# A change to a kernel

A Trainium2 kernel in Tile. Each change is traced through the code before it is run; then its result is given, and at the end why.

## The inputs

From the reference program:

~~~python
kernel_name = 'mk_xattn_seq_d2_seqx_r2_f949a3'
~~~

The reference program's inputs, by name, type and shape:

~~~text
x: float32 [8, 100, 640]
ctx_2048: float32 [8, 722, 1024]
fside_S_0: float32 [100]
L0_xattn_Wq: float32 [640, 640]
L0_xattn_Wk: float32 [640, 1024]
L0_xattn_Wv: float32 [640, 1024]
L0_xattn_Wk_ip: float32 [640, 1024]
L0_xattn_Wv_ip: float32 [640, 1024]
L0_xattn_Wo: float32 [640, 640]
L0_xattn_bo: float32 [640]
L1_xattn_Wq: float32 [640, 640]
L1_xattn_Wk: float32 [1024, 640]
L1_xattn_Wv: float32 [1024, 640]
L1_xattn_Wk_ip: float32 [1024, 640]
L1_xattn_Wv_ip: float32 [1024, 640]
L1_xattn_Wout: float32 [640, 640]
L1_xattn_bout: float32 [640]
~~~

## The kernel

This version passes the check below. Lines that stand in the diff are not repeated here, as marked.

~~~python
import math
from contextlib import ExitStack
import concourse.bass as bass
import concourse.tile as tile
from concourse import mybir
from concourse.masks import make_identity
from concourse._compat import with_exitstack
F32 = mybir.dt.float32
AF = mybir.ActivationFunctionType
ALU = mybir.AluOpType
AX = mybir.AxisListType
P = 128
B = 8
S = 100
C = 640
CC = 1024
NT = 77
NI = 645
NL = NI - 5 * P
NK = NI + NT
KA = 512
KB = NK - KA
H = 20
D = C // H
NC_ = C // P
NCC = CC // P
NTAIL = NL + NT
# ... lines 28 to 36 stand in the diff
    tc: tile.TileContext,
    x_t: bass.AP,
    ip_t: bass.AP,
    text_t: bass.AP,
    left_t: bass.AP,
    text_n: bass.AP,
    mask: bass.AP,
    bias: bass.AP,
    wq: list,
    wkt: list,
    wvt: list,
    wki: list,
    wvi: list,
    wo: list,
    out: bass.AP,
):
    nc = tc.nc
# ... lines 54 to 69 stand in the diff
    mask_sb = const.tile([S, 2], F32, tag="mask", name="mask_sb")
    nc.vector.memset(mask_sb[:, 0:1], 1.0)
    def load_rows(pool, src, n, tag, name, bufs):
        tiles = []
        for k in range(n):
            t = pool.tile([P, C], F32, tag=tag, name=f"{name}_{k}", bufs=bufs)
# ... lines 76 to 92 stand in the diff
        if evac_turn[0]:
            nc.scalar.copy(dst, src)
# ... lines 95 to 105 stand in the diff
        xt = fp.tile([P, B, NC_, S], F32, tag="x", name="xt")
        wq0 = []
        nc.sync.dma_start(xt, x_t)
        for k in range(NC_):
            wq0 += load_rows(fp, wq[0][k * P : (k + 1) * P, :], 1, "wq", f"wq0_{k}", NC_)
        text_sb, wkt0 = [], []
        for k in range(NCC):
            t = fp.tile([P, B * NT], F32, tag="text", name=f"text_{k}", bufs=NCC)
            nc.sync.dma_start(t, text_t[k])
            text_sb.append(t)
            wkt0 += load_rows(fp, wkt[0][k * P : (k + 1) * P, :], 1, "wt", f"wkt0_{k}", 12)
        left_sb = fp.tile([P, NCC, B * NL], F32, tag="left", name="left_sb")
        nc.sync.dma_start(left_sb, left_t)
        nc.sync.dma_start(bias_sb, bias.rearrange("l p c -> p l c"))
        nc.sync.dma_start(mask_sb[:, 1:2], mask)
        for c in range(NC_):
            ps = ps_f.tile([P, 1024], F32, tag="f", name=f"psq_{c}")
            for g in range(2):
                for k in range(NC_):
                    nc.tensor.matmul(
                        ps[:, g * 512 : g * 512 + 4 * S],
                        lhsT=wq0[k][:, c * P : (c + 1) * P],
                        rhs=xt[:, 4 * g : 4 * g + 4, k, :],
                        start=(k == 0),
                        stop=(k == NC_ - 1),
                    )
            t = fp.tile([P, B * S], F32, tag="q", name=f"q0_{c}", bufs=2)
            nc.scalar.activation(
                t.rearrange("p (g n) -> p g n", g=2),
                ps.rearrange("p (g n) -> p g n", g=2)[:, :, : 4 * S],
# ... lines 136 to 142 stand in the diff
                ps = ps_f.tile([P, 1024], F32, tag="f", name=f"pskt_{l}_{c}")
                for g in range(2):
                    for k in range(NCC):
                        nc.tensor.matmul(
                            ps[:, g * 512 : g * 512 + half],
                            lhsT=w[k][:, c * P : (c + 1) * P],
                            rhs=text_sb[k][:, g * half : (g + 1) * half],
                            start=(k == 0),
                            stop=(k == NCC - 1),
                        )
                t = fp.tile([P, C], F32, tag="ev", name=f"kt_{l}_{c}", bufs=3)
                evac(
                    t[:, : 2 * half].rearrange("p (g n) -> p g n", g=2),
                    ps.rearrange("p (g n) -> p g n", g=2)[:, :, :half],
                )
                nc.gpsimd.dma_start(kt_d[l][c], t[:, : 2 * half])
        def rows_by_weights(lhs, w, m, name, dst):
            ps = ps_f.tile([P, 1024], F32, tag="f", name=f"ps{name}")
            for g in range(2):
                for k in range(NCC):
                    nc.tensor.matmul(
                        ps[:m, g * 512 : g * 512 + 320],
                        lhsT=lhs[k],
                        rhs=w[k][:, g * 320 : (g + 1) * 320],
                        start=(k == 0),
                        stop=(k == NCC - 1),
                    )
            t = fp.tile([P, C], F32, tag="ev", name=name, bufs=3)
            evac(
                t[:m].rearrange("p (g n) -> p g n", g=2),
                ps.rearrange("p (g n) -> p g n", g=2)[:m, :, :320],
            )
            nc.gpsimd.dma_start(dst, t[:m])
        def text_v(l, w):
            for r in range(0, B * NT, P):
                m = min(P, B * NT - r)
                rows_by_weights([t[:, r : r + m] for t in text_sb], w, m, f"vt_{l}_{r}", vt_d[l][r : r + m, :])
        def left_v(l, w):
            rows_by_weights([left_sb[:, k, :] for k in range(NCC)], w, B * NL, f"vl_{l}", vl_d[l])
        def wt(src, name):
            return load_rows(fp, src, NCC, "wt", name, 12)
        with tc.manual_schedule(engines={mybir.EngineType.PE}):
            wvt0 = wt(wvt[0], "wvt0")
            text_k(0, wkt0)
            text_v(0, wvt0)
            wkt1 = wt(wkt[1], "wkt1")
            text_k(1, wkt1)
            wvt1 = wt(wvt[1], "wvt1")
# ... lines 191 to 207 stand in the diff
    one = ctx.enter_context(tc.tile_pool(name="one", bufs=1))
    ks, vs, qs_, vts, sems, texts, kt5 = {}, {}, {}, {}, {}, {}, {}
    group_of = {u: (g, us.index(u)) for g, us in enumerate(GROUPS) for u in us}
    hsg, resg = {}, {}
# ... lines 212 to 219 stand in the diff
        t = tpool.tile([NTAIL, C], F32, tag="vt", name=f"vt_{u}")
# ... lines 221 to 273 stand in the diff
            )
        st = stat.tile([S, 3], F32, tag="sst", name=f"sst_{u}", bufs=2)
        tp = one.tile([S, NT], F32, tag="tp", name=f"tp_{u}")
        nc.vector.tensor_reduce(st[:, 0:1], ps[:S, :NT], AX.X, ALU.max, negate=True)
        nc.scalar.activation(tp, ps[:S, :NT], AF.Exp, bias=st[:, 0:1], accum_out=st[:, 1:2])
        nc.vector.reciprocal(st[:, 2:3], st[:, 1:2])
# ... lines 280 to 322 stand in the diff
            r, ps[:, :cols].rearrange("p (b s) -> p b s", s=S), bias_sb[:, l, c : c + 1], r, ALU.add, ALU.add
        )
# ... lines 325 to 345 stand in the diff
        if part == 0:
            pr[u, c] = ppool.tile([S, 4, NK], F32, tag="p", name=f"p_{u}_{c}")
            stats[u, c] = stat.tile([S, 14, 4], F32, tag="st", name=f"st_{u}_{c}")
        sc = ps_sc.tile([P, 4, 512], F32, tag="sc", name=f"sc_{u}_{c}_{part}")
        for i in range(4):
            rows = slice(32 * i, 32 * i + 32)
            nc.tensor.matmul(
                sc[:S, i, : k1 - k0], lhsT=qs_[u][rows, c, :], rhs=ks[u, c][rows, k0:k1], start=True, stop=True
            )
        p, st, l = pr[u, c], stats[u, c], u // B
        n = min(k1, NI) - k0
        if l == 0:
            nc.vector.tensor_reduce(st[:, part, :], sc[:S, :, :n], AX.X, ALU.max, negate=True)
        for i in range(4):
            if l == 0:
                img, sign = sc[:S, i, :n], 1.0
            else:
                img, sign = p[:, i, k0 : k0 + n], -1.0
                nc.vector.tensor_tensor_reduce(
                    out=img, in0=sc[:S, i, :n], in1=sems[u][:, k0 : k0 + n], scale=-1.0, scalar=3.0e38,
                    op0=ALU.add, op1=ALU.min, accum_out=st[:, part, i : i + 1],
                )
            nc.scalar.activation(
                p[:, i, k0 : k0 + n], img, AF.Exp, bias=st[:, part, i : i + 1], scale=sign,
                accum_out=st[:, 3 + part, i : i + 1],
            )
        if part == 0:
            return
        nc.vector.tensor_reduce(st[:, 2, :], sc[:S, :, n:KB], AX.X, ALU.max, negate=True)
        for i in range(4):
            nc.scalar.activation(
                p[:, i, NI:], sc[:S, i, n:KB], AF.Exp, bias=st[:, 2, i : i + 1], accum_out=st[:, 5, i : i + 1]
            )
        lo, f, rz, mul = st[:, 6, :], st[:, 7:9, :], st[:, 9:11, :], st[:, 11:13, :]
        nc.vector.tensor_tensor(lo, st[:, 0, :], st[:, 1, :], ALU.min)
        nc.vector.tensor_tensor(f, lo.unsqueeze(1).to_broadcast([S, 2, 4]), st[:, 0:2, :], ALU.subtract)
        nc.scalar.activation(f, f, AF.Exp)
        nc.vector.tensor_tensor(st[:, 3:5, :], st[:, 3:5, :], f, ALU.mult)
        nc.vector.tensor_tensor(st[:, 4, :], st[:, 3, :], st[:, 4, :], ALU.add)
        nc.vector.reciprocal(rz, st[:, 4:6, :])
        nc.vector.scalar_tensor_tensor(
            mul, f, mask_sb[:, l : l + 1], rz[:, 0:1, :].to_broadcast([S, 2, 4]), ALU.mult, ALU.mult
        )
        for i in range(4):
            nc.gpsimd.tensor_scalar(p[:, i, :KA], p[:, i, :KA], mul[:, 0, i : i + 1], None, ALU.mult)
        nc.vector.tensor_tensor(
            p[:, :, KA:NI], p[:, :, KA:NI], mul[:, 1, :].unsqueeze(2).to_broadcast([S, 4, NI - KA]), ALU.mult
        )
        nc.vector.tensor_tensor(
            p[:, :, NI:], p[:, :, NI:], rz[:, 1, :].unsqueeze(2).to_broadcast([S, 4, NT]), ALU.mult
        )
    pts = {}
    def transposes(u, c, j):
        if j == 0:
            pts[u, c] = one.tile([P, 6, 4 * S], F32, tag="pt", name=f"pt_{u}_{c}")
        rows = P if j < 5 else NTAIL
        ps = ps_pt.tile([P, 512], F32, tag="pt", name=f"pspt_{u}_{c}_{j}")
        for i in range(4):
            nc.tensor.transpose(
                ps[:rows, i * S : (i + 1) * S], pr[u, c][:, i, j * P : j * P + rows], ident[:S, :S]
            )
        dst, src = pts[u, c][:rows, j, :], ps[:rows, : 4 * S]
        if j % 3 == 2:
            nc.scalar.copy(dst, src)
        else:
            nc.vector.tensor_copy(dst, src)
# ... lines 412 to 425 stand in the diff
                nc.tensor.matmul(
# ... lines 427 to 539 stand in the diff
        for c in range(NC_):
            out_piece(len(GROUPS) - 1, c)
def kernel(
    x, ctx_2048, fside_S_0,
    L0_xattn_Wq, L0_xattn_Wk, L0_xattn_Wv, L0_xattn_Wk_ip, L0_xattn_Wv_ip, L0_xattn_Wo, L0_xattn_bo,
    L1_xattn_Wq, L1_xattn_Wk, L1_xattn_Wv, L1_xattn_Wk_ip, L1_xattn_Wv_ip, L1_xattn_Wout, L1_xattn_bout,
):
    import numpy as np
    import concourse.bacc as bacc
    from concourse.bass_utils import run_bass_kernel_spmd
    cx = np.asarray(ctx_2048)
    nc = bacc.Bacc("TRN2", target_bir_lowering=False, num_devices=1)
    arrays = {}
    def given(name, a):
        a = np.ascontiguousarray(a)
        arrays[name] = a
        return nc.dram_tensor(name, a.shape, mybir.dt.from_np(a.dtype), kind="ExternalInput").ap()
    x_t = given("x_t", np.asarray(x).reshape(B, S, NC_, P).transpose(3, 0, 2, 1))
    ip_t = given("ip_t", cx[:, NT:].transpose(0, 2, 1).reshape(B, NCC, P, NI))
    text_t = given("text_t", cx[:, :NT].transpose(2, 0, 1).reshape(NCC, P, B * NT))
    left_t = given("left_t", cx[:, NT + 5 * P :].transpose(2, 0, 1).reshape(NCC, P, B * NL).transpose(1, 0, 2))
    text_n = given("text_n", cx[:, :NT])
    mask = given("mask", np.asarray(fside_S_0).reshape(S, 1))
    bias = given(
        "bias", np.stack([np.asarray(L0_xattn_bo), np.asarray(L1_xattn_bout)]).reshape(2, NC_, P).transpose(0, 2, 1)
    )
    w = []
    for name, first, second in (
        ("wq", L0_xattn_Wq, L1_xattn_Wq),
        ("wkt", L0_xattn_Wk, L1_xattn_Wk),
        ("wvt", L0_xattn_Wv, L1_xattn_Wv),
        ("wki", L0_xattn_Wk_ip, L1_xattn_Wk_ip),
        ("wvi", L0_xattn_Wv_ip, L1_xattn_Wv_ip),
        ("wo", L0_xattn_Wo, L1_xattn_Wout),
    ):
        w.append([given(f"{name}0", np.asarray(first).T), given(f"{name}1", np.asarray(second))])
    out = nc.dram_tensor("out_0", (B, P, NC_, S), F32, kind="ExternalOutput").ap()
    with tile.TileContext(nc) as tc:
        two_layer_xattn(tc, x_t, ip_t, text_t, left_t, text_n, mask, bias, *w, out)
    r = run_bass_kernel_spmd(nc, [arrays], core_ids=[0])
    got = r.results[0]["out_0"]
    return np.ascontiguousarray(got.transpose(0, 3, 2, 1).reshape(B, S, C))
~~~

## The check

Each version is built for the chip and then run in the instruction-level simulator with its race detector on. The run must end, and the outputs must be finite and agree with the reference within bounds. A version can fail by a data race, a semaphore race, a deadlock, NaN or inf, wrong values, a read of memory that it has not written, or a refusal by the build. The simulator fills memory that was never written with NaN and refuses most reads of bytes that still belong to an earlier tile. Tile gives a tile its slot at its first write; tiles of one tag take their slots in the order in which the code first writes them, while other ready work may be reordered; a deadlock over slots is found when the kernel is built.

## Change 1, to the kernel above

~~~diff
--- before.py
+++ after.py
@@ -28,9 +28,14 @@
 SCALE = 1.0 / math.sqrt(D)
 SEM_SCALE = 0.5
 NU = 2 * B
-G0 = 3 * P
-GCOLS = ((0, G0), (G0, C))
-GROUPS = [[0, 1, 2, 3], [4, 5, 6, 7], [8, 9, 10, 11], [12, 13, 14], [15]]
+HC = C // 2
+HK = NCC // 2
+NB = 5
+BLOCKS = [(j * P, (j + 1) * P if j < NB - 1 else NI) for j in range(NB)]
+NX = NI - (NB - 1) * P
+BIG = [(0, 256), (256, 512), (512, NI)]
+PAIRS = [(2 * i, 2 * i + 1) for i in range(NU // 2 - 1)]
+GROUPS = [list(p) for p in PAIRS] + [[NU - 2], [NU - 1]]
 @with_exitstack
 def two_layer_xattn(
     ctx: ExitStack,
@@ -54,16 +59,18 @@
     PSUM = bass.MemoryType.PSUM
     const = ctx.enter_context(tc.tile_pool(name="const", bufs=1))
     wpool = ctx.enter_context(tc.tile_pool(name="w", bufs=1))
-    cpool = ctx.enter_context(tc.tile_pool(name="ctx", bufs=16))
+    cpool = ctx.enter_context(tc.tile_pool(name="ctx", bufs=2))
     dram = ctx.enter_context(tc.tile_pool(name="scratch", bufs=1, space=bass.MemoryType.DRAM))
     kt_d = [[dram.tile([P, B * NT], F32, tag=f"kt{l}_{c}", name=f"kt_d{l}_{c}") for c in range(NC_)] for l in range(2)]
     vt_d = [dram.tile([B * NT, C], F32, tag=f"vt{l}", name=f"vt_d{l}") for l in range(2)]
     vl_d = [dram.tile([B * NL, C], F32, tag=f"vl{l}", name=f"vl_d{l}") for l in range(2)]
-    x1_d = [dram.tile([P, 4, NC_, S], F32, tag=f"x1_{g}", name=f"x1_d{g}") for g in range(2)]
+    x1_d = [dram.tile([P, 2, NC_, S], F32, tag=f"x1_{g}", name=f"x1_d{g}") for g in range(B // 2)]
     q_d = [
-        [dram.tile([P, B, S], F32, tag=f"q0_{c}", name=f"q_d0_{c}") for c in range(NC_)],
-        [[dram.tile([P, 4, S], F32, tag=f"q1_{g}_{c}", name=f"q_d1_{g}_{c}") for c in range(NC_)] for g in range(2)],
+        [dram.tile([P, 2, NC_, S], F32, tag=f"q{l}_{g}", name=f"q_d{l}_{g}") for g in range(B // 2)] for l in range(2)
     ]
+    k_d = [dram.tile([P, NC_, NI], F32, tag=f"k_{u}", name=f"k_d{u}") for u in range(NU)]
+    v_d = [dram.tile([NB * P, C], F32, tag=f"v_{u}", name=f"v_d{u}") for u in range(NU)]
+    g_d = [dram.tile([NT, NI], F32, tag=f"g_{b}", name=f"g_d{b}") for b in range(B)]
     ident = const.tile([P, P], F32, tag="ident", name="ident")
     make_identity(nc, ident)
     bias_sb = const.tile([P, 2, NC_], F32, tag="bias", name="bias_sb")
@@ -76,17 +83,6 @@
             nc.sync.dma_start(t, src[k * P : (k + 1) * P, :])
             tiles.append(t)
         return tiles
-    def load_cols(src, n0, n1, tag, name):
-        t = wpool.tile([P, NCC, n1 - n0], F32, tag=tag, name=name)
-        nc.sync.dma_start(t, src.rearrange("(k p) n -> p k n", p=P)[:, :, n0:n1])
-        return t
-    def load_ctx(u):
-        tiles = []
-        for k in range(NCC):
-            t = cpool.tile([P, NI], F32, tag="ctx", name=f"ctx_{u}_{k}")
-            nc.sync.dma_start(t, ip_t[u % B, k])
-            tiles.append(t)
-        return tiles
     evac_turn = [0]
     def evac(dst, src):
         evac_turn[0] ^= 1
@@ -95,11 +91,41 @@
         else:
             nc.vector.tensor_copy(dst, src)
     W = {}
-    ctxs = {}
-    def load_wv(l, g):
-        W["v", g] = load_cols(wvi[l], *GCOLS[g], f"wv{g}", f"wvi{l}_{g}")
-    def load_wk(l, c):
-        W["k", c] = load_cols(wki[l], c * P, (c + 1) * P, f"wk{c}", f"wki{l}_{c}")
+    def load_quarters(kind, src, n):
+        rows = src.rearrange("(k p) n -> p k n", p=P)
+        for i in range(2):
+            for j in range(2):
+                load_quarter(kind, rows, n, i, j)
+    def load_quarter(kind, rows, n, i, j):
+        t = wpool.tile([P, HK, n], F32, tag=f"w{kind}{i}{j}", name=f"w{kind}{i}{j}")
+        nc.sync.dma_start(t, rows[:, HK * i : HK * (i + 1), n * j : n * (j + 1)])
+        W[kind, f"b{i + 1}{j + 1}"] = t
+    def weight_sums(kind, n):
+        b11, b12, b21, b22 = (W[kind, f"b{x}"] for x in ("11", "12", "21", "22"))
+        t2, t3, t4 = (wpool.tile([P, HK, n], F32, tag=f"w{kind}t{x}", name=f"w{kind}t{x}") for x in (2, 3, 4))
+        nc.vector.tensor_tensor(t3, b22, b12, ALU.subtract)
+        nc.vector.tensor_tensor(b12, b12, b11, ALU.subtract)
+        nc.vector.tensor_tensor(t2, b22, b12, ALU.subtract)
+        nc.vector.tensor_tensor(t4, b21, t2, ALU.subtract)
+        W[kind, "t1"], W[kind, "t2"], W[kind, "t3"], W[kind, "t4"] = b12, t2, t3, t4
+    def load_wv(l):
+        load_quarters("v", wvi[l], HC)
+        weight_sums("v", HC)
+    def load_wk(l):
+        load_quarters("k", wki[l], 2 * P)
+        weight_sums("k", 2 * P)
+        W["k", 4] = wpool.tile([P, NCC, P], F32, tag="wk4", name=f"wk4_{l}")
+        nc.sync.dma_start(W["k", 4], wki[l].rearrange("(k p) n -> p k n", p=P)[:, :, 4 * P :])
+    def load_x(us, n0, n1):
+        n = n1 - n0
+        if len(us) == 2:
+            t = cpool.tile([P, 2, NCC, NX], F32, tag="x", name=f"x_{us[0]}_{n0}")
+            for i, u in enumerate(us):
+                nc.sync.dma_start(t[:, i, :, :n], ip_t[u % B].rearrange("k p n -> p k n")[:, :, n0:n1])
+        else:
+            t = cpool.tile([P, NCC, 2 * NX], F32, tag="x", name=f"x_{us[0]}_{n0}")
+            nc.sync.dma_start(t[:, :, :n], ip_t[us[0] % B].rearrange("k p n -> p k n")[:, :, n0:n1])
+        return t
     with ExitStack() as es:
         fp = es.enter_context(tc.tile_pool(name="first", bufs=1))
         ps_f = es.enter_context(tc.tile_pool(name="ps_first", bufs=3, space=PSUM))
@@ -136,7 +162,10 @@
                 AF.Copy,
                 scale=SCALE,
             )
-            nc.gpsimd.dma_start(q_d[0][c], t.rearrange("p (b s) -> p b s", s=S))
+            for g in range(B // 2):
+                nc.gpsimd.dma_start(
+                    q_d[0][g][:, :, c, :], t[:, 2 * g * S : 2 * (g + 1) * S].rearrange("p (b s) -> p b s", s=S)
+                )
         def text_k(l, w):
             half = B * NT // 2
             for c in range(NC_):
@@ -191,17 +220,15 @@
             text_v(1, wvt1)
             left_v(0, wt(wvi[0], "wl0"))
             left_v(1, wt(wvi[1], "wl1"))
-            load_wk(0, 0)
-            ctxs[0] = load_ctx(0)
-            load_wv(0, 0)
-            load_wv(0, 1)
-            for c in range(1, NC_):
-                load_wk(0, c)
+            load_wv(0)
+            load_wk(0)
     ps_sc = ctx.enter_context(tc.tile_pool(name="ps_sc", bufs=1, space=PSUM))
     ps_pt = ctx.enter_context(tc.tile_pool(name="ps_pt", bufs=2, space=PSUM))
     ps_pj = ctx.enter_context(tc.tile_pool(name="ps_pj", bufs=2, space=PSUM))
-    vpool = ctx.enter_context(tc.tile_pool(name="v", bufs=5))
-    kpool = ctx.enter_context(tc.tile_pool(name="k", bufs=3))
+    spool = ctx.enter_context(tc.tile_pool(name="sums", bufs=1))
+    opool = ctx.enter_context(tc.tile_pool(name="made", bufs=2))
+    kpool = ctx.enter_context(tc.tile_pool(name="k", bufs=2))
+    vpool = ctx.enter_context(tc.tile_pool(name="v", bufs=2))
     tpool = ctx.enter_context(tc.tile_pool(name="tail", bufs=2))
     ppool = ctx.enter_context(tc.tile_pool(name="p", bufs=2))
     stat = ctx.enter_context(tc.tile_pool(name="stat", bufs=3))
@@ -212,8 +239,7 @@
     def load_q(u):
         l, b = divmod(u, B)
         t = tpool.tile([P, NC_, S], F32, tag="q", name=f"q_{u}")
-        for c in range(NC_):
-            nc.sync.dma_start(t[:, c, :], q_d[0][c][:, b, :] if l == 0 else q_d[1][b // 4][c][:, b % 4, :])
+        nc.sync.dma_start(t, q_d[l][b // 2][:, b % 2])
         qs_[u] = t
     def load_vt(u):
         l, b = divmod(u, B)
@@ -221,53 +247,219 @@
         nc.sync.dma_start(t[:NL], vl_d[l][b * NL : (b + 1) * NL, :])
         nc.sync.dma_start(t[NL:], vt_d[l][b * NT : (b + 1) * NT, :])
         vts[u] = t
+    def load_k(u, c):
+        l, b = divmod(u, B)
+        t = kpool.tile([P, NK], F32, tag="k", name=f"k_{u}_{c}")
+        nc.sync.dma_start(t[:, :NI], k_d[u][:, c, :])
+        nc.sync.dma_start(t[:, NI:], kt_d[l][c][:, b * NT : (b + 1) * NT])
+        ks[u, c] = t
+    def load_v(u, c):
+        t = vpool.tile([P, NB, P], F32, tag="v", name=f"v_{u}_{c}")
+        nc.sync.dma_start(t, v_d[u].rearrange("(j p) n -> p j n", p=P)[:, :, c * P : (c + 1) * P])
+        vs[u, c] = t
     def load_sem(u):
         b = u % B
-        t = one.tile([NT, CC], F32, tag="textn", name=f"textn_{u}")
-        nc.sync.dma_start(t, text_n[b])
-        texts[u] = t
         t = one.tile([P, NC_, NT], F32, tag="kt5", name=f"kt5_{u}")
         for c in range(NC_):
             nc.sync.dma_start(t[:, c, :], kt_d[1][c][:, b * NT : (b + 1) * NT])
         kt5[u] = t
+    def load_g(u):
+        t = one.tile([NT, NI], F32, tag="g", name=f"g_{u}")
+        nc.sync.dma_start(t, g_d[u % B])
+        texts[u] = t
     def load_res(g):
         us = GROUPS[g]
         l, b = divmod(us[0], B)
-        t = one.tile([P, 4, NC_, S], F32, tag="res", name=f"res_{g}")
+        t = one.tile([P, 2, NC_, S], F32, tag="res", name=f"res_{g}")
         n = len(us)
         if l == 0:
             nc.sync.dma_start(t[:, :n], x_t[:, b : b + n])
         else:
-            nc.sync.dma_start(t[:, :n], x1_d[b // 4][:, b % 4 : b % 4 + n])
+            nc.sync.dma_start(t[:, :n], x1_d[b // 2][:, b % 2 : b % 2 + n])
         resg[g] = t
-    def v_piece(u, g, j):
-        n0, n1 = GCOLS[g]
-        n = n1 - n0
-        v = vpool.tile([P, n], F32, tag=f"v{g}", name=f"v{g}_{u}_{j}")
-        vs.setdefault((u, g), []).append(v)
-        ps = ps_pj.tile([P, 512], F32, tag="pj", name=f"psv_{u}_{g}_{j}")
-        for k in range(NCC):
-            nc.tensor.matmul(
-                ps[:, :n], lhsT=ctxs[u][k][:, j * P : (j + 1) * P], rhs=W["v", g][:, k, :],
-                start=(k == 0), stop=(k == NCC - 1),
-            )
-        nc.scalar.copy(v, ps[:, :n])
-    def k_tile(u, c):
-        l, b = divmod(u, B)
-        ks[u, c] = kpool.tile([P, NK], F32, tag="k", name=f"k_{u}_{c}")
-        nc.sync.dma_start(ks[u, c][:, NI:], kt_d[l][c][:, b * NT : (b + 1) * NT])
-    def k_piece(u, c, g):
-        n0, n1 = ((0, 323), (323, NI))[g]
-        ps = ps_pj.tile([P, 512], F32, tag="pj", name=f"psk_{u}_{c}_{g}")
-        for k in range(NCC):
-            nc.tensor.matmul(
-                ps[:, : n1 - n0], lhsT=W["k", c][:, k, :], rhs=ctxs[u][k][:, n0:n1],
-                start=(k == 0), stop=(k == NCC - 1),
-            )
-        nc.scalar.copy(ks[u, c][:, n0:n1], ps[:, : n1 - n0])
+    def product_ps(name):
+        return ps_pj.tile([P, 512], F32, tag="pj", name=name)
+    def seven(name, product, area):
+        c11, c12, c21, c22 = area
+        ps = {}
+        n = c11.free_size()
+        def flat(which):
+            a = ps[which][:, :n]
+            return a if len(c11.shape) == 2 else a.rearrange("p (r n) -> p r n", r=c11.shape[1])
+        def first():
+            ps["a"] = product_ps(f"{name}_a")
+            product(ps["a"], 1, False)
+            nc.scalar.copy(c11, flat("a"))
+        def sixth():
+            ps["b"] = product_ps(f"{name}_b")
+            product(ps["b"], 6, False)
+            nc.vector.tensor_tensor(c12, flat("b"), c11, ALU.add)
+        def second():
+            product(ps["a"], 2, True)
+            nc.scalar.copy(c11, flat("a"))
+        def seventh():
+            ps["c"] = product_ps(f"{name}_c")
+            product(ps["c"], 7, False)
+            nc.vector.tensor_tensor(c21, flat("c"), c12, ALU.add)
+        def fifth():
+            ps["d"] = product_ps(f"{name}_d")
+            product(ps["d"], 5, False)
+            nc.vector.tensor_tensor(c22, flat("d"), c21, ALU.add)
+        def fourth():
+            ps["e"] = product_ps(f"{name}_e")
+            product(ps["e"], 4, False)
+            nc.vector.tensor_tensor(c21, flat("e"), c21, ALU.add)
+        def third():
+            product(ps["d"], 3, True)
+            nc.vector.tensor_tensor(c12, flat("d"), c12, ALU.add)
+        return [first, sixth, second, seventh, fifth, fourth, third]
+    WHICH = {1: "b11", 2: "b21", 3: "b22", 4: "t4", 5: "t1", 6: "t2", 7: "t3"}
+    def pair_tasks(us):
+        l = us[0] // B
+        tasks, xs = [], {}
+        if l:
+            text = {}
+            def load_text():
+                text[0] = one.tile([P, NCC, 2 * NT], F32, tag="textt", name=f"textt_{us[0]}")
+                b = us[0] % B
+                nc.sync.dma_start(text[0], text_t.rearrange("k p n -> p k n")[:, :, b * NT : (b + 2) * NT])
+            tasks.append((0.0, load_text))
+        for j, (n0, n1) in enumerate(BLOCKS):
+            n = n1 - n0
+            sums, vo, ko = {}, {}, {}
+            def begin(j=j, n=n, sums=sums, vo=vo, ko=ko):
+                if j == 0:
+                    xs[0] = load_x(us, *BLOCKS[0])
+                if j + 1 < NB:
+                    xs[j + 1] = load_x(us, *BLOCKS[j + 1])
+                x = xs[j][:, :, :, :n]
+                t = spool.tile([P, 4, HK, NX], F32, tag="s", name=f"s_{us[0]}_{j}")
+                a11, a12, a21, a22 = (x[:, i, HK * h : HK * (h + 1)] for i in range(2) for h in range(2))
+                s1, s2, s3, s4 = (t[:, i, :, :n] for i in range(4))
+                nc.vector.tensor_tensor(s1, a21, a22, ALU.add)
+                nc.vector.tensor_tensor(s2, s1, a11, ALU.subtract)
+                nc.vector.tensor_tensor(s3, a11, a21, ALU.subtract)
+                nc.vector.tensor_tensor(s4, a12, s2, ALU.subtract)
+                sums.update({1: a11, 2: a12, 3: s4, 4: a22, 5: s1, 6: s2, 7: s3})
+                vo[0] = opool.tile([P, 2, C], F32, tag="vo", name=f"vo_{us[0]}_{j}")
+                ko[0] = opool.tile([P, 2, NC_, NX], F32, tag="ko", name=f"ko_{us[0]}_{j}")
+            def last_k(j=j, n=n, ko=ko):
+                ps = product_ps(f"psk4_{us[0]}_{j}")
+                for k in range(NCC):
+                    nc.tensor.matmul(
+                        ps[:, : 2 * n], lhsT=W["k", 4][:, k, :], rhs=xs[j][:, :, k, :n],
+                        start=(k == 0), stop=(k == NCC - 1),
+                    )
+                nc.scalar.copy(ko[0][:, :, 4, :n], ps[:, : 2 * n].rearrange("p (i n) -> p i n", i=2))
+            def text_by_image(i, j=j, n0=n0, n=n):
+                ps = ps_pt.tile([P, 512], F32, tag="pt", name=f"psg_{us[i]}_{j}")
+                for k in range(NCC):
+                    nc.tensor.matmul(
+                        ps[:NT, :n], lhsT=text[0][:, k, i * NT : (i + 1) * NT], rhs=xs[j][:, i, k, :n],
+                        start=(k == 0), stop=(k == NCC - 1),
+                    )
+                t = one.tile([NT, NX], F32, tag="gst", name=f"gst_{us[i]}_{j}", bufs=2)
+                nc.scalar.copy(t[:, :n], ps[:NT, :n])
+                nc.sync.dma_start(g_d[us[i] % B][:, n0 : n0 + n], t[:, :n])
+            def v_product(ps, which, go_on, sums=sums):
+                for k in range(HK):
+                    nc.tensor.matmul(
+                        ps[:, :HC], lhsT=sums[which][:, k, :P], rhs=W["v", WHICH[which]][:, k, :],
+                        start=(k == 0 and not go_on), stop=(k == HK - 1), skip_group_check=True,
+                    )
+            def k_product(ps, which, go_on, sums=sums, n=n):
+                for r in range(2):
+                    for k in range(HK):
+                        nc.tensor.matmul(
+                            ps[:, r * n : (r + 1) * n],
+                            lhsT=W["k", WHICH[which]][:, k, r * P : (r + 1) * P], rhs=sums[which][:, k, :],
+                            start=(r == 0 and k == 0 and not go_on), stop=(k == HK - 1), skip_group_check=True,
+                        )
+            def v_step(i, j=j, vo=vo, made={}, v_product=v_product):
+                if i == 0:
+                    o = vo[0]
+                    made[j] = seven(
+                        f"psv_{us[0]}_{j}", v_product, (o[:, 0, :HC], o[:, 0, HC:], o[:, 1, :HC], o[:, 1, HC:])
+                    )
+                made[j][i]()
+                if i == 6:
+                    for h, u in enumerate(us):
+                        nc.sync.dma_start(v_d[u][j * P : (j + 1) * P, :], vo[0][:, h])
+            def k_step(i, j=j, n0=n0, n=n, ko=ko, made={}, k_product=k_product):
+                if i == 0:
+                    o = ko[0]
+                    made[j] = seven(
+                        f"psk_{us[0]}_{j}", k_product,
+                        tuple(o[:, h, 2 * m : 2 * m + 2, :n] for h in range(2) for m in range(2)),
+                    )
+                made[j][i]()
+                if i == 6:
+                    for h, u in enumerate(us):
+                        nc.sync.dma_start(k_d[u][:, :, n0 : n0 + n], ko[0][:, h, :, :n])
+            tasks.append((0.0, begin))
+            tasks.append((3.6, last_k))
+            if l:
+                tasks += [(1.8, lambda i=i, f=text_by_image: f(i)) for i in range(2)]
+            tasks += [(2.15, lambda i=i, f=v_step: f(i)) for i in range(7)]
+            tasks += [(1.8, lambda i=i, f=k_step: f(i)) for i in range(7)]
+        return tasks
+    def single_tasks(u, cs, halves, with_text=False):
+        tasks, xs, text = [], {}, {}
+        def quarter(kind, k, h):
+            return W[kind, f"b{k // HK + 1}{h + 1}"][:, k % HK]
+        for m, (n0, n1) in enumerate(BIG):
+            n = n1 - n0
+            def begin(m=m):
+                if m == 0:
+                    xs[0] = load_x((u,), *BIG[0])
+                    if with_text:
+                        b = u % B
+                        text[0] = one.tile([P, NCC, 2 * NT], F32, tag="textt", name=f"textt_{u}")
+                        nc.sync.dma_start(
+                            text[0][:, :, :NT], text_t.rearrange("k p n -> p k n")[:, :, b * NT : (b + 1) * NT]
+                        )
+                if m + 1 < len(BIG):
+                    xs[m + 1] = load_x((u,), *BIG[m + 1])
+            def k_one(c, m=m, n0=n0, n=n):
+                ps = product_ps(f"psk1_{u}_{c}_{m}")
+                for k in range(NCC):
+                    w = W["k", 4][:, k] if c == 4 else quarter("k", k, c // 2)[:, c % 2 * P : (c % 2 + 1) * P]
+                    nc.tensor.matmul(
+                        ps[:, :n], lhsT=w, rhs=xs[m][:, k, :n], start=(k == 0), stop=(k == NCC - 1)
+                    )
+                t = opool.tile([P, 256], F32, tag="ko", name=f"ko1_{u}_{c}_{m}")
+                nc.scalar.copy(t[:, :n], ps[:, :n])
+                nc.sync.dma_start(k_d[u][:, c, n0 : n0 + n], t[:, :n])
+            def v_one(j, h, m=m, n0=n0):
+                ps = product_ps(f"psv1_{u}_{j}_{h}")
+                at = j * P - n0
+                for k in range(NCC):
+                    nc.tensor.matmul(
+                        ps[:, :HC], lhsT=xs[m][:, k, at : at + P], rhs=quarter("v", k, h),
+                        start=(k == 0), stop=(k == NCC - 1),
+                    )
+                t = opool.tile([P, HC], F32, tag="vo", name=f"vo1_{u}_{j}_{h}")
+                nc.scalar.copy(t, ps[:, :HC])
+                nc.sync.dma_start(v_d[u][j * P : (j + 1) * P, h * HC : (h + 1) * HC], t)
+            def text_one(m=m, n0=n0, n=n):
+                ps = ps_pt.tile([P, 512], F32, tag="pt", name=f"psg_{u}_{m}")
+                for k in range(NCC):
+                    nc.tensor.matmul(
+                        ps[:NT, :n], lhsT=text[0][:, k, :NT], rhs=xs[m][:, k, :n],
+                        start=(k == 0), stop=(k == NCC - 1),
+                    )
+                t = one.tile([NT, 2 * NX], F32, tag="gst", name=f"gst_{u}_{m}", bufs=2)
+                nc.scalar.copy(t[:, :n], ps[:NT, :n])
+                nc.sync.dma_start(g_d[u % B][:, n0 : n0 + n], t[:, :n])
+            tasks.append((0.0, begin))
+            tasks += [(0.0137 * n, lambda c=c, f=k_one: f(c)) for c in cs]
+            tasks += [(4.3, lambda j=j, h=h, f=v_one: f(j, h)) for j in range(n0 // P, n1 // P) for h in halves]
+            if with_text:
+                tasks.append((0.0137 * n, text_one))
+        return tasks
     sem_state = {}
     def sem_logits(u):
-        ps = ps_pj.tile([P, 512], F32, tag="pj", name=f"psm1_{u}")
+        ps = ps_pt.tile([P, 512], F32, tag="pt", name=f"psm1_{u}")
         for c in range(NC_):
             nc.tensor.matmul(
                 ps[:S, :NT], lhsT=qs_[u][:, c, :], rhs=kt5[u][:, c, :], start=(c == 0), stop=(c == NC_ - 1)
@@ -280,43 +472,33 @@
         nc.vector.tensor_scalar(tp, tp, st[:, 2:3], None, ALU.mult)
         sem_state[u] = tp
     def sem_transpose(u):
-        ps = ps_pj.tile([P, 512], F32, tag="pj", name=f"psm2_{u}")
+        ps = ps_pt.tile([P, 512], F32, tag="pt", name=f"psm2_{u}")
         nc.tensor.transpose(ps[:NT, :S], sem_state[u], ident[:S, :S])
         tpt = one.tile([NT, S], F32, tag="tpt", name=f"tpt_{u}")
         nc.scalar.copy(tpt, ps[:NT, :S])
-        sem_state[u] = (tpt, one.tile([P, NCC, S], F32, tag="qs", name=f"qs_{u}"))
-    def sem_query(u, g):
-        tpt, qs = sem_state[u]
-        ps = ps_pj.tile([P, 512], F32, tag="pj", name=f"psm3_{u}_{g}")
-        for k in range(4):
-            kk = 4 * g + k
-            nc.tensor.matmul(
-                ps[:, k * S : (k + 1) * S], lhsT=texts[u][:, kk * P : (kk + 1) * P], rhs=tpt, start=True, stop=True
-            )
-        nc.scalar.copy(qs[:, 4 * g : 4 * g + 4, :].rearrange("p k s -> p (k s)"), ps[:, : 4 * S])
+        sem_state[u] = tpt
     def sem_scores(u, g):
-        qs = sem_state[u][1]
         if g == 0:
             sems[u] = tpool.tile([S, NI], F32, tag="sem", name=f"sem_{u}")
         n0, n1 = ((0, 323), (323, NI))[g]
-        ps = ps_pj.tile([P, 512], F32, tag="pj", name=f"psm4_{u}_{g}")
-        for k in range(NCC):
-            nc.tensor.matmul(
-                ps[:S, : n1 - n0], lhsT=qs[:, k, :], rhs=ctxs[u][k][:, n0:n1], start=(k == 0), stop=(k == NCC - 1)
-            )
+        ps = ps_pt.tile([P, 512], F32, tag="pt", name=f"psm4_{u}_{g}")
+        nc.tensor.matmul(ps[:S, : n1 - n0], lhsT=sem_state[u], rhs=texts[u][:, n0:n1], start=True, stop=True)
         nc.scalar.activation(sems[u][:, n0:n1], ps[:S, : n1 - n0], AF.Copy, scale=SEM_SCALE * SCALE)
+    wos, qst = {}, {}
+    def load_wo(kind, src, g):
+        for c in range(NC_):
+            t = wpool.tile([P, NC_, P], F32, tag="wo", name=f"{kind}_{g}_{c}", bufs=2)
+            nc.sync.dma_start(t, src.rearrange("(k p) n -> p k n", p=P)[:, :, c * P : (c + 1) * P])
+            wos[kind, g, c] = t
     def out_piece(g, c):
         us = GROUPS[g]
         l, n = us[0] // B, len(us)
         res, cols = resg[g], len(us) * S
-        ps = ps_pj.tile([P, 512], F32, tag="pj", name=f"pso_{g}_{c}")
+        ps = ps_pt.tile([P, 512], F32, tag="pt", name=f"pso_{g}_{c}")
         for k in range(NC_):
             nc.tensor.matmul(
-                ps[:, :cols],
-                lhsT=W["o", l][k][:, c * P : (c + 1) * P],
-                rhs=hsg[g][:, k, :n, :].rearrange("p b s -> p (b s)"),
-                start=(k == 0),
-                stop=(k == NC_ - 1),
+                ps[:, :cols], lhsT=wos["o", g, c][:, k, :], rhs=hsg[g][:, :n, k, :],
+                start=(k == 0), stop=(k == NC_ - 1),
             )
         r = res[:, :n, c, :]
         nc.vector.scalar_tensor_tensor(
@@ -325,21 +507,22 @@
         if l:
             b = us[0] % B
             nc.gpsimd.dma_start(out.rearrange("b p c s -> p b c s")[:, b : b + n, c, :], r)
-        else:
-            nc.gpsimd.dma_start(x1_d[g][:, :, c, :], r)
+        elif c == NC_ - 1:
+            nc.gpsimd.dma_start(x1_d[g], res)
     def q_piece(g, c):
-        ps = ps_pj.tile([P, 512], F32, tag="pj", name=f"psq1_{g}_{c}")
+        if c == 0:
+            qst[g] = one.tile([P, 2, NC_, S], F32, tag="qst", name=f"qst_{g}")
+        ps = ps_pt.tile([P, 512], F32, tag="pt", name=f"psq1_{g}_{c}")
         for k in range(NC_):
             nc.tensor.matmul(
-                ps[:, : 4 * S],
-                lhsT=W["q"][k][:, c * P : (c + 1) * P],
-                rhs=resg[g][:, :, k, :],
-                start=(k == 0),
-                stop=(k == NC_ - 1),
-            )
-        t = one.tile([P, 4 * S], F32, tag="qst", name=f"qst_{g}_{c}", bufs=2)
-        nc.scalar.activation(t, ps[:, : 4 * S], AF.Copy, scale=SCALE)
-        nc.gpsimd.dma_start(q_d[1][g][c], t.rearrange("p (b s) -> p b s", s=S))
+                ps[:, : 2 * S], lhsT=wos["q", g, c][:, k, :], rhs=resg[g][:, :, k, :],
+                start=(k == 0), stop=(k == NC_ - 1),
+            )
+        nc.scalar.activation(
+            qst[g][:, :, c, :], ps[:, : 2 * S].rearrange("p (b s) -> p b s", s=S), AF.Copy, scale=SCALE
+        )
+        if c == NC_ - 1:
+            nc.gpsimd.dma_start(q_d[1][g], qst[g])
     pr, stats, sct = {}, {}, {}
     def scores(u, c, part):
         k0, k1 = ((0, KA), (KA, NK))[part]
@@ -412,14 +595,13 @@
     def values(u, c):
         g, at = group_of[u]
         if c == 0 and at == 0:
-            hsg[g] = one.tile([P, NC_, 4, S], F32, tag="hs", name=f"hs_{g}")
+            hsg[g] = one.tile([P, 2, NC_, S], F32, tag="hs", name=f"hs_{g}")
         pt = pts[u, c]
         ps = ps_pt.tile([P, 512], F32, tag="pt", name=f"pv_{u}_{c}")
-        n0 = c * P - GCOLS[c // 3][0]
         for j in range(6):
             for i in range(4):
                 if j < 5:
-                    lhs = vs[u, c // 3][j][:, n0 + i * D : n0 + (i + 1) * D]
+                    lhs = vs[u, c][:, j, i * D : (i + 1) * D]
                 else:
                     lhs = vts[u][:, (4 * c + i) * D : (4 * c + i + 1) * D]
                 rows = P if j < 5 else NTAIL
@@ -427,113 +609,115 @@
                     ps[32 * i : 32 * i + 32, :S], lhsT=lhs, rhs=pt[:rows, j, i * S : (i + 1) * S],
                     start=(j == 0), stop=(j == 5),
                 )
-        nc.vector.tensor_copy(hsg[g][:, c, at, :], ps[:, :S])
-    def period_work(u, p):
-        work = []
-        nu, kc = (u, p + 1) if p < 4 else (u + 1, 0)
-        if nu < NU:
-            work.append((9.1, lambda: k_tile(nu, kc)))
-            kp = [(4.56, lambda g=g: k_piece(nu, kc, g)) for g in range(2)]
-        else:
-            kp = []
-        work = [w for w in work]
-        vp = lambda u_, g, j: ((5.2, 3.5)[g], lambda: v_piece(u_, g, j))
-        if p == 4:
-            if u + 1 < NU:
-                v2 = [vp(u + 1, 0, 0), vp(u + 1, 0, 1)]
-                if u + 1 >= B:
-                    w = u + 1
-                    seq = [
-                        (1.0, lambda: sem_logits(w)), kp[0], (0.3, lambda: sem_transpose(w)), kp[1],
-                        (1.0, lambda: sem_query(w, 0)), (1.0, lambda: sem_query(w, 1)), v2[0],
-                        (4.56, lambda: sem_scores(w, 0)), (4.56, lambda: sem_scores(w, 1)), v2[1],
-                    ]
-                else:
-                    seq = kp + v2
-            else:
-                seq = []
-        elif p == 0:
-            seq = kp + [vp(u, 0, j) for j in (2, 3, 4)]
-        else:
-            seq = kp + [vp(u, 1, j) for j in ((0, 1), (2, 3), (4,))[p - 1]]
-            g = next((g for g, us in enumerate(GROUPS) if us[-1] == u - 1), None)
-            if g is not None and p == 1:
-                seq = [(3.4, lambda c=c: out_piece(g, c)) for c in range(NC_)] + seq
-            if g is not None and g < 2 and p == 2:
-                seq = seq + [(3.4, lambda c=c: q_piece(g, c)) for c in range(NC_)]
-        pre = [f for _, f in work[:1]] if nu < NU else []
-        return pre, seq
+        nc.vector.tensor_copy(hsg[g][:, at, c, :], ps[:, :S])
+    def production():
+        plan = []
+        for i in range(1, len(PAIRS)):
+            tasks = pair_tasks(PAIRS[i])
+            if i == B // 2 - 1:
+                at = max(n for n, (t, _) in enumerate(tasks) if t == 2.15) + 1
+                tasks = tasks[:at] + [(0.0, lambda: load_wv(1))] + tasks[at:] + [(0.0, lambda: load_wk(1))]
+            plan.append((10 * (i - 1), 10 * i - 0.6, tasks))
+        def plain_weights():
+            for kind, src, n in (("v", wvi[1], HC), ("k", wki[1], 2 * P)):
+                load_quarter(kind, src.rearrange("(k p) n -> p k n", p=P), n, 0, 1)
+        u, n = NU - 2, 5 * (NU - 4)
+        plan.append((n, n + 9.4, [(0.0, plain_weights)] + single_tasks(u, (0, 1, 2), (0, 1), True)))
+        n += 10
+        plan.append((n, n + 1.5, single_tasks(u, (3, 4), ())))
+        plan.append((n + 1.5, n + 4.5, single_tasks(u + 1, (0,), (0,), True)))
+        n += 5
+        plan.append((n - 0.5, n + 0.5, single_tasks(u + 1, (1,), ())))
+        plan.append((n + 0.5, n + 1.5, single_tasks(u + 1, (2,), ())))
+        plan.append((n + 1.5, n + 2.5, single_tasks(u + 1, (3,), (1,))))
+        plan.append((n + 2.5, n + 3.5, single_tasks(u + 1, (4,), ())))
+        timed = []
+        for a, b, tasks in plan:
+            total, done = sum(t for t, _ in tasks), 0.0
+            for t, f in tasks:
+                timed.append((a + (b - a) * done / total, f))
+                done += t
+        return timed
+    def small_work(u, p):
+        at = [[] for _ in range(4)]
+        if p == 4 and NU > u + 1 >= B:
+            w = u + 1
+            at[0].append(lambda: sem_logits(w))
+            at[1].append(lambda: sem_transpose(w))
+            at[3] += [lambda g=g: sem_scores(w, g) for g in range(2)]
+        g = next((g for g, us in enumerate(GROUPS) if us[-1] == u - 1), None)
+        if g is not None and p == 1:
+            for i, c in enumerate(range(NC_)):
+                at[min(i, 3)].append(lambda c=c: out_piece(g, c))
+        if g is not None and g < B // 2 and p == 2:
+            for i, c in enumerate(range(NC_)):
+                at[min(i, 3)].append(lambda c=c: q_piece(g, c))
+        return at
     def loads(u, p):
-        l = u // B
         g = next((g for g, us in enumerate(GROUPS) if us[-1] == u - 1), None)
         if p == 0:
-            if u + 1 < NU:
-                load_q(u + 1) if u + 1 < B else None
-            if u in [us[-1] for us in GROUPS]:
-                load_res([us[-1] for us in GROUPS].index(u))
-                W["o", l] = load_rows(wpool, wo[l], NC_, "wo", f"wo{l}_{u}", NC_)
-        if p == 1:
-            if u == B - 1:
-                load_wv(1, 0)
-            if u + 1 < NU:
-                load_vt(u + 1)
-                if u + 1 >= B:
-                    load_q(u + 1)
-                    load_sem(u + 1)
-                ctxs[u + 1] = load_ctx(u + 1)
-        if p == 2 and g is not None and g < 2:
-            W["q"] = load_rows(wpool, wq[1], NC_, "wo", f"wq1_{g}", NC_)
-        if u == B - 1:
-            if p >= 1:
-                load_wk(1, p - 1)
-            if p == 4:
-                load_wv(1, 1)
-        if u == B and p == 0:
-            load_wk(1, 4)
-    def spread(seq, n):
-        total, out_, acc, at = sum(t for t, _ in seq), [[] for _ in range(n)], 0.0, 0
-        for t, f in seq:
-            while at < n - 1 and acc + t / 2 > total * (at + 1) / n:
-                at += 1
-            out_[at].append(f)
-            acc += t
-        return out_
+            for i, us in enumerate(GROUPS):
+                if us[-1] == u:
+                    load_res(i)
+            if g is not None:
+                load_wo("o", wo[GROUPS[g][0] // B], g)
+        if p == 1 and g is not None and g < B // 2:
+            load_wo("q", wq[1], g)
+        if p == 3 and u + 1 < NU:
+            load_vt(u + 1)
+            load_q(u + 1)
+            if u + 1 >= B:
+                load_sem(u + 1)
     def run(fs):
         for f in fs:
             f()
     with tc.manual_schedule(engines={mybir.EngineType.PE}):
+        for _, f in pair_tasks(PAIRS[0]):
+            f()
         load_q(0)
         load_vt(0)
-        k_tile(0, 0)
-        k_piece(0, 0, 0)
-        k_piece(0, 0, 1)
-        v_piece(0, 0, 0)
-        v_piece(0, 0, 1)
+        load_k(0, 0)
+        todo = production()
+        done = [0]
+        def make(until):
+            while done[0] < len(todo) and todo[done[0]][0] < until:
+                todo[done[0]][1]()
+                done[0] += 1
         last = None
         for u in range(NU):
             for p in range(NC_):
+                n = NC_ * u + p
+                at = small_work(u, p)
                 loads(u, p)
-                pre, seq = period_work(u, p)
-                places = spread(seq, 4)
-                run(pre)
                 scores(u, p, 0)
-                run(places[0])
+                make(n + 0.25)
+                run(at[0])
                 if last:
                     transposes(*last, 0)
                     transposes(*last, 1)
-                run(places[1])
+                make(n + 0.5)
+                if p == 4 and NU > u + 1 >= B:
+                    load_g(u + 1)
+                run(at[1])
                 if last:
                     transposes(*last, 2)
                     transposes(*last, 3)
                 scores(u, p, 1)
-                run(places[2])
+                make(n + 0.75)
+                load_v(u, p)
+                nu, np_ = (u, p + 1) if p < 4 else (u + 1, 0)
+                if nu < NU:
+                    load_k(nu, np_)
+                run(at[2])
                 if last:
                     transposes(*last, 4)
                     transposes(*last, 5)
-                run(places[3])
+                make(n + 1)
+                run(at[3])
                 if last:
                     values(*last)
                 last = (u, p)
+        load_wo("o", wo[1], len(GROUPS) - 1)
         for j in range(6):
             transposes(*last, j)
         values(*last)
~~~

### Trace

1. The hunks in order.
- Constants: `HC`=320, `HK`=4, `NB`=5, `NX`=133, `BLOCKS`, `BIG`, seven `PAIRS`, and `GROUPS` = pairs plus [14], [15].
- Pools and DRAM: `ctx` gets bufs=2. `x1_d`/`q_d` are stored by pair, and `k_d`, `v_d`, `g_d` are new.
- Weights: quarters plus `weight_sums` (in-place `b12`), tags `wv..`, `wk..`, `wk4`; `load_x` has tag `x`.
- First stage: `q_d[0]` stores by pair; `load_wv(0)`, `load_wk(0)`.
- Pools `sums`, `made`, `k`, `v` at bufs 1, 2, 2, 2.
- Loads from the new scratch; `seven`, `pair_tasks`, `single_tasks`.
- Sem, out and q pieces move to `ps_pt`; `wo` has bufs=2.
- `values` indexing, `production`, `small_work`, `loads` and the main loop.

2. Does the seven-product algebra hold? `weight_sums` gives t3=b22-b12, then b12:=b12-b11 (T1), t2=b22-T1, t4=b21-t2. The sums are s1=a21+a22, s2=s1-a11, s3=a11-a21, s4=a12-s2. The steps give:
- c11=M1, c12=M6+M1, then c11=M1+M2;
- c21=M7+c12, c22=M5+c21, c21+=a22·t4, c12+=M5+M3.

These are Winograd's formulas, with the sign of the fourth product folded into t4. `sixth` reads c11 before `second` overwrites it. The row index is the image and the column index the weight half, as in `o[:, h, 2 * m : 2 * m + 2, :n]`. The algebra closes.

3. PSUM accumulation. `k_product` starts only at r=0, k=0, into `ps[:, r*n:(r+1)*n]`, at most 266 columns of one bank. The Trainium skill's PSUM page says the start clears bits over the whole bank, and that a later matmul without it overwrites where a bit is clear. So r=1 overwrites on its first k and adds afterwards. `second` and `third` use go_on=True, and every bit is then set, so they add. A read between the two by ScalarE or VectorE leaves the bits alone. Both row groups have 128 output partitions, so no partial quadrant is involved.

4. Slots of `pj`, bufs=2: a and b; c takes b's slot, whose last read is in `sixth`, before `seventh`. d and e take those of a and c (last accesses `second`'s copy and the read in `seventh`); `third` uses d. Nothing else in the loop takes `pj` between steps of one `seven`, since sem, out, q and text pieces use `ps_pt`. Banks: ps_sc 4 + 2 + 2 = 8. Closed.

5. SBUF bytes per partition in the main stage:
- const 608
- w: 7·5120 + 7·4096 + 4096 + 2·2560 = 73728
- ctx 2·8512 = 17024
- one: pt 9600, res, hs and qst 12000, textt 4928, g 2592, gst 2176, kt5 1568, tp+tpt 736 = 33600
- sums 8512
- made 10240 + 10688 = 20928
- k 5824, v 5120
- tail 4032 + 5120 + 5184 = 14336
- p 23104, stat 736

The sum is 203520 against about 212992 (208 KiB). The first stage has 91360 + 94592 = 185952. Both fit.

6. Is scratch always written before it is read, in program order? Pair i occupies times 10(i-1) to 10i-0.6. `load_k(2i, 0)` runs at n=10i-1 after `make(n + 0.75)`, bound 10i-0.25, so all of pair i is emitted. `load_g` follows `make(n + 0.5)`, bound 10i-0.5, still past 10i-0.6. Pair 0 is made before the loop.
- Unit 14: times 60 to 69.4 make c 0-2, both V halves and g; `load_k(14,0)` at 69.75. Chunks 3, 4 end at 71.5; `load_k(14,3)` comes at 72.75.
- Unit 15: c 0, V half 0 and g end at 74.5, each task strictly below it; `make(74.5)` covers `load_g(15)`. c 1 ends 75.5, read after 75.75; c 2 76.5 against 76.75; c 3 and V half 1 77.5 against 77.75; c 4 78.5 against 78.75. `load_v(15,2)` needs columns 256..383, so half 1, and comes after `make(77.75)`.

V rows 0..639 come from j=0..4 (`range(n0 // P, n1 // P)` yields 0,1; 2,3; 4). The five left rows come from `vl_d`. Closed.

7. Does a single unit read the altered b12? `plain_weights` is the first task at time 60. It calls `load_quarter(kind, ..., n, 0, 1)`, which rebinds `W[kind, "b12"]` to a fresh copy. Pair 6 ended at 59.4, so T1 has no later reader. `load_wv(1)` is inserted after the last 2.15 task of pair 3, and `load_wk(1)` at its end; the products look up `W` when they run, so pair 3 keeps layer 0.

8. Slots that the code claims before the old tile's last use. `load_res(7)` at u=14, p=0 asks for the one `res` slot, while `out_piece(6, c)` still uses res_6 at p=1. Is that a cycle? `out_piece(6)` needs res_6, hs_6 and `wo` tiles, none of which depends on res_7. The waiting load can be passed by other ready loads, so the `wo` loads behind it proceed. The version before does the same with `wt`: sixteen tiles on 12 slots ahead of `text_k(0, wkt0)`.

`load_wo` writes five tiles on two slots: tile 2 waits for `out_piece(c=0)`, which needs only tile 0. Load order equals use order, o then q. Acyclic.

9. Other tags. `x`: at `begin(j)` tiles j and j+1 are live and j-1 is finished. `s`: rewritten after the prior block's products. `hs`: `values(14, 0)` runs at the end of (14,1), after `run(at[3])` with the last out pieces. `k`: (u,p+1) replaces (u,p-1), finished. `v`: `load_v(u,p)` replaces (u,p-2), finished. `g` and `kt5`: the previous unit's sem work is over. `qst`: stored at c=4, one per group.

10. Layer link. `q_piece(g)` runs at u=2g+2, p=2, for g 0..3, the last at u=8; its `q_d[1][3]` is first read for unit 14 at u=13. `q_d[1][0]` is written at u=2 and read at u=7. `x1_d[3]` is stored at u=8, p=1, and read at u=14. `load_res` slices `b % 2 : b % 2 + n` fit both pairs and singles.

11. Semantic path. `g_d` holds text·ctx as [77, 645]. `sem_scores` multiplies `tpt` [77,100] by it in two pieces (323 and 322 columns), which reassociates the removed `sem_query`. Units 8..13 get it by pairs, 14 and 15 by `text_one`. Scale is unchanged.

12. Operand legality. Each `tensor_tensor` in `seven` has one PSUM input, the other in SBUF. DMAs touch SBUF and DRAM only. Moving widths are at most 323. V uses `sums[which][:, k, :P]`, so block 4's extra 5 columns are left out. `free_size()` on the K view should give 2n and on V 320; the helper itself is not printed. Tile names repeat (`wv01`), but the tags separate the slots.

13. Weighing: no fault was found. The riskiest accesses are the scratch reads that trail production by a fraction of a period, closed by `make(n + 0.75)` before `load_k` and `load_v`. Next are the early slot claims on `res` and `wo`, which have no cycle. Residual doubt rests on unprinted helpers (`free_size`, `skip_group_check`) and on the builder's slot handling. The forecast is a pass.

Verdict before the run: it passes the check (chance of passing: 82 in 100).

### Result

The version passed the check. It also gave the right result on a Trainium2 chip.

## Why change 1 passed

A near version produced NaN or inf:

~~~text
NonfiniteError: k_d2_94 has 17024 nan elements, 20.62015503875969%
~~~

From that version to this one (the hunks that bear on the fault; 4 others are left out):

~~~diff
--- before.py
+++ after.py
@@ -248,5 +248,5 @@
         nc.sync.dma_start(t[NL:], vt_d[l][b * NT : (b + 1) * NT, :])
         vts[u] = t
-    def load_kv(u, c):
+    def load_k(u, c):
         l, b = divmod(u, B)
         t = kpool.tile([P, NK], F32, tag="k", name=f"k_{u}_{c}")
@@ -254,4 +254,5 @@
         nc.sync.dma_start(t[:, NI:], kt_d[l][c][:, b * NT : (b + 1) * NT])
         ks[u, c] = t
+    def load_v(u, c):
         t = vpool.tile([P, NB, P], F32, tag="v", name=f"v_{u}_{c}")
         nc.sync.dma_start(t, v_d[u].rearrange("(j p) n -> p j n", p=P)[:, :, c * P : (c + 1) * P])
@@ -616,10 +618,10 @@
                 at = max(n for n, (t, _) in enumerate(tasks) if t == 2.15) + 1
                 tasks = tasks[:at] + [(0.0, lambda: load_wv(1))] + tasks[at:] + [(0.0, lambda: load_wk(1))]
-            plan.append((10 * (i - 1), 10 * i - 0.5, tasks))
+            plan.append((10 * (i - 1), 10 * i - 0.6, tasks))
         def plain_weights():
             for kind, src, n in (("v", wvi[1], HC), ("k", wki[1], 2 * P)):
                 load_quarter(kind, src.rearrange("(k p) n -> p k n", p=P), n, 0, 1)
         u, n = NU - 2, 5 * (NU - 4)
-        plan.append((n, n + 9.5, [(0.0, plain_weights)] + single_tasks(u, (0, 1, 2), (0, 1), True)))
+        plan.append((n, n + 9.4, [(0.0, plain_weights)] + single_tasks(u, (0, 1, 2), (0, 1), True)))
         n += 10
         plan.append((n, n + 1.5, single_tasks(u, (3, 4), ())))
@@ -654,7 +656,4 @@
     def loads(u, p):
         g = next((g for g, us in enumerate(GROUPS) if us[-1] == u - 1), None)
-        nu, np_ = (u, p + 1) if p < 4 else (u + 1, 0)
-        if nu < NU:
-            load_kv(nu, np_)
         if p == 0:
             for i, us in enumerate(GROUPS):
@@ -704,4 +705,8 @@
                 scores(u, p, 1)
                 make(n + 0.75)
+                load_v(u, p)
+                nu, np_ = (u, p + 1) if p < 4 else (u + 1, 0)
+                if nu < NU:
+                    load_k(nu, np_)
                 run(at[2])
                 if last:
~~~

The easiest place to break is the reload of produced keys from the DRAM scratch `k_d`. Production is timed in fractions of a period, and a load emitted before the matching store reads bytes nobody has written yet. In this version `make(n + 0.75)` precedes `load_k(nu, np_)`. For unit 2 the load falls at n=9, bound 9.75, and pair 1's plan ends at 9.4.

In the near version `load_kv(nu, np_)` stood in `loads(u, p)`, ahead of that period's `make` calls. At n=9 the latest `make` that had run was `make(n + 1)` of n=8, bound 9. A layer-0 pair block costs 3.6 + 7·2.15 + 7·1.8 = 31.25, five blocks 156.25. With the old end of 9.5, the last K step, which issues the last block's stores, sits at 9.5·154.45/156.25, about 9.39, so it came after the load.

The message fits: 128·133 = 17024 elements are NaN, and 17024 of 128·645 = 82560 is 20.62 %. That is exactly the last block, columns 512 to 644, of one chunk, likely of unit 2 by the name `k_d2`. The rule comes from the code and the check's NaN fill: Tile orders a read after earlier-emitted writes, so a store emitted later cannot supply it.

The trace in hindsight. The forecast was right. Step 6 decided it: it compared the production ends with the `make` bounds before `load_k` and `load_g`, and before `load_v(15,2)`, which is the line between the two versions. Its recounted bounds hold: 9.75 against 9.4 for unit 2, 69.75 against 69.4, 72.75 against 71.5, 78.75 against 78.5. The sums of step 5 recount to 203520 and 185952.

One remark of step 12 is false: a repeat of the name `wv01` repeats its tag too, and `wpool` has `bufs=1`, so those tiles share one slot in turn and are not separated by tag. Its width bound of 323 holds for the changed matmuls only, since `scores` still moves 512 columns. Neither alters the verdict. Step 8 rests on the rule stated under the check, that other ready work may be reordered past a waiting load; the pass settles that no slot cycle arises. Step 12 rests on the unprinted `free_size` helper, and the pass settles that too, as the correct chip result does for the values.

To carry over. When production into DRAM scratch is spread over a timed plan, compare for each reload the plan time of the last store it needs with the bound of the last `make` emitted before it, above all for the first chunk of each unit.
